# Edge-gate MLP stage: one-hot types built by a broadcast matmul and ScalarE, with the logit sums and the final gating moved from VectorE to ScalarE

A Trainium2 kernel in raw Bass, reviewed for correctness before it was run.

## The reference

~~~python
import numpy as np
import jax
import jax.numpy as jnp
def _softmax(x, axis=-1):
    return jax.nn.softmax(x, axis=axis)
def _gelu(x):
    return jax.nn.gelu(x, approximate=True)
def _silu(x):
    return jax.nn.silu(x)
def _sigmoid(x):
    return jax.nn.sigmoid(x)
def _layernorm(x, axis=-1, eps=1e-05):
    m = jnp.mean(x, axis=axis, keepdims=True)
    v = jnp.var(x, axis=axis, keepdims=True)
    return (x - m) / jnp.sqrt(v + eps)
def _scatter_add(tgt, idx, src, axis=0):
    return tgt.at[idx].add(src)
def _segment_sum(src, seg, n):
    return jax.ops.segment_sum(src, seg, n)
kernel_name = 'mk_gnn_resnorm_d4_gnn_r64_0a89d3'
def setup_inputs(seed: int=0):
    np.random.seed(seed)
    _w = jnp.asarray
    def _rec_inputs():
        import jax
        import jax.numpy as jnp
        _gk = jax.random.key(seed)
        x = -0.0001006 + 1 * jax.random.normal(jax.random.fold_in(_gk, 1), (100000, 48), jnp.float32)
        src = jax.random.randint(jax.random.fold_in(_gk, 2), (25000,), 0, 100000, jnp.int32)
        dst = jax.random.randint(jax.random.fold_in(_gk, 3), (25000,), 0, 100000, jnp.int32)
        _o = jnp.argsort(dst, stable=True)
        src = src[_o]
        dst = dst[_o]
        edge_attr_40 = jax.random.uniform(jax.random.fold_in(_gk, 13), (25000, 40), jnp.float32, 0.0, 1)
        edge_attr_48 = -4.21973e-05 + 0.999841 * jax.random.normal(jax.random.fold_in(_gk, 14), (25000, 48), jnp.float32)
        edge_weight = jax.random.uniform(jax.random.fold_in(_gk, 16), (25000,), jnp.float32, 0.0, 6.99999)
        node_type_119 = jax.random.randint(jax.random.fold_in(_gk, 17), (100000,), 0, 119, jnp.int32)
        node_vec = jax.random.uniform(jax.random.fold_in(_gk, 18), (100000,), jnp.float32, 0.0, 1.49999)
        return (x, src, dst, edge_attr_40, edge_attr_48, edge_weight, node_type_119, node_vec)
    x, src, dst, edge_attr_40, edge_attr_48, edge_weight, node_type_119, node_vec = _rec_inputs()
    def _L0_gnn_setup():
        import jax, jax.numpy as jnp
        import numpy as np
        N_NODES = 100000
        N_EDGES = 25000
        D_FEAT = 48
        key = jax.random.key(seed)
        k1, k2, k3, k4 = jax.random.split(key, 4)
        node_feat = jax.random.normal(k1, (N_NODES, D_FEAT), dtype=jnp.float32)
        edge_feat = jax.random.normal(k2, (N_EDGES, D_FEAT), dtype=jnp.float32)
        src = jax.random.randint(k3, (N_EDGES,), 0, N_NODES, dtype=jnp.int32)
        dst = jax.random.randint(k4, (N_EDGES,), 0, N_NODES, dtype=jnp.int32)
        eps = jnp.zeros((1,), dtype=jnp.float32)
        return {'node_feat': node_feat, 'edge_feat': edge_feat, 'src': src, 'dst': dst, 'eps': eps}
    _L0_gnn_all = _L0_gnn_setup()
    _L0_gnn_in = {k: v for k, v in _L0_gnn_all.items() if k in ('eps',)}
    del _L0_gnn_all
    def _L1_gnn_setup():
        import jax, jax.numpy as jnp
        import numpy as np
        N_NODES = 50000
        N_EDGES = 25000
        D_IN = 48
        D_OUT = 48
        key = jax.random.key(seed)
        k1, k2, k3, k4 = jax.random.split(key, 4)
        features = jax.random.normal(k1, (N_NODES, D_IN), dtype=jnp.float32)
        src = jax.random.randint(k2, (N_EDGES,), 0, N_NODES, dtype=jnp.int64)
        dst = jax.random.randint(k3, (N_EDGES,), 0, N_NODES, dtype=jnp.int64)
        std = np.sqrt(2.0 / (D_IN + D_OUT))
        W = jax.random.normal(k4, (D_OUT, D_IN), dtype=jnp.float32) * std
        b = jnp.zeros((D_OUT,), dtype=jnp.float32)
        return {'features': features, 'src': src, 'dst': dst, 'W': W, 'b': b}
    _L1_gnn_all = _L1_gnn_setup()
    _L1_gnn_in = {k: v for k, v in _L1_gnn_all.items() if k in ('W', 'b')}
    del _L1_gnn_all
    def _L2_gnn_setup():
        import jax, jax.numpy as jnp
        import numpy as np
        N_NODES = 100000
        N_EDGES = 25000
        IN_F = 48
        OUT_F = 48
        key = jax.random.key(seed)
        k1, k2, k3, k4 = jax.random.split(key, 4)
        x = jax.random.normal(k1, (N_NODES, IN_F), dtype=jnp.float32)
        edge_index = jax.random.randint(k2, (2, N_EDGES), 0, N_NODES, dtype=jnp.int32)
        bound = 1.0 / np.sqrt(IN_F)
        W = jax.random.uniform(k3, (OUT_F, IN_F), minval=-bound, maxval=bound, dtype=jnp.float32)
        b = jax.random.uniform(k4, (OUT_F,), minval=-bound, maxval=bound, dtype=jnp.float32)
        return {'x': x, 'edge_index': edge_index, 'W': W, 'b': b}
    _L2_gnn_all = _L2_gnn_setup()
    _L2_gnn_in = {k: v for k, v in _L2_gnn_all.items() if k in ('W', 'b')}
    del _L2_gnn_all
    def _L3_gnn_setup():
        import jax, jax.numpy as jnp
        import numpy as np
        CUTOFF = 6.0
        LN_EPS = 1e-05
        key = jax.random.key(seed)
        ks = jax.random.split(key, 16)
        N, E, H, R, NEL, G = (50000, 12500, 48, 40, 119, 32)
        inp = {'h': jax.random.normal(ks[0], (N, H), jnp.float32), 'edge_index': jax.random.randint(ks[1], (2, E), 0, N, jnp.int64), 'edge_attr': jax.random.uniform(ks[2], (E, R), jnp.float32), 'distances': jax.random.uniform(ks[3], (E,), jnp.float32) * 7.0, 'atom_z': jax.random.randint(ks[4], (N,), 0, NEL, jnp.int64), 'node_mult': jax.random.uniform(ks[5], (N,), jnp.float32) + 0.5, 'batch': jnp.zeros((N,), jnp.int64), 'W1': jax.random.normal(ks[6], (H, R), jnp.float32) / np.sqrt(R), 'b1': jax.random.normal(ks[7], (H,), jnp.float32) * 0.01, 'W2': jax.random.normal(ks[8], (H, H), jnp.float32) / np.sqrt(H), 'b2': jax.random.normal(ks[9], (H,), jnp.float32) * 0.01, 'emb': jax.random.normal(ks[10], (NEL, G), jnp.float32) * 0.01, 'adaptW': jax.random.normal(ks[11], (G, G), jnp.float32) * 0.01, 'gamma': jnp.ones((H,), jnp.float32), 'beta': jnp.zeros((H,), jnp.float32)}
        return inp
    _L3_gnn_all = _L3_gnn_setup()
    _L3_gnn_in = {k: v for k, v in _L3_gnn_all.items() if k in ('W1', 'b1', 'W2', 'b2', 'emb', 'adaptW', 'gamma', 'beta')}
    del _L3_gnn_all
    return {'x': x, 'src': src, 'dst': dst, 'edge_attr_40': edge_attr_40, 'edge_attr_48': edge_attr_48, 'edge_weight': edge_weight, 'node_type_119': node_type_119, 'node_vec': node_vec, 'L0_gnn_eps': _L0_gnn_in['eps'], 'L1_gnn_W': _L1_gnn_in['W'], 'L1_gnn_b': _L1_gnn_in['b'], 'L2_gnn_W': _L2_gnn_in['W'], 'L2_gnn_b': _L2_gnn_in['b'], 'L3_gnn_W1': _L3_gnn_in['W1'], 'L3_gnn_b1': _L3_gnn_in['b1'], 'L3_gnn_W2': _L3_gnn_in['W2'], 'L3_gnn_b2': _L3_gnn_in['b2'], 'L3_gnn_emb': _L3_gnn_in['emb'], 'L3_gnn_adaptW': _L3_gnn_in['adaptW'], 'L3_gnn_gamma': _L3_gnn_in['gamma'], 'L3_gnn_beta': _L3_gnn_in['beta']}
def reference(x, src, dst, edge_attr_40, edge_attr_48, edge_weight, node_type_119, node_vec, L0_gnn_eps, L1_gnn_W, L1_gnn_b, L2_gnn_W, L2_gnn_b, L3_gnn_W1, L3_gnn_b1, L3_gnn_W2, L3_gnn_b2, L3_gnn_emb, L3_gnn_adaptW, L3_gnn_gamma, L3_gnn_beta):
    import jax
    import jax.numpy as jnp
    def _L0_gnn_ref(node_feat, edge_feat, src, dst, eps):
        import jax, jax.numpy as jnp
        import numpy as np
        N_NODES = 100000
        N_EDGES = 25000
        D_FEAT = 48
        m = jax.nn.relu(node_feat[src] + edge_feat)
        neigh = jax.ops.segment_sum(m, dst, num_segments=N_NODES)
        return (1.0 + eps[0]) * node_feat + neigh
    def _L1_gnn_ref(features, src, dst, W, b):
        import jax, jax.numpy as jnp
        import numpy as np
        N_NODES = 50000
        N_EDGES = 25000
        D_IN = 48
        D_OUT = 48
        n = features.shape[0]
        ones = jnp.ones(src.shape[0], dtype=features.dtype)
        out_deg = jax.ops.segment_sum(ones, src, num_segments=n)
        in_deg = jax.ops.segment_sum(ones, dst, num_segments=n)
        ci = jax.lax.rsqrt(jnp.maximum(out_deg, 1.0))
        cj = jax.lax.rsqrt(jnp.maximum(in_deg, 1.0))
        msg = features[src] * ci[src][:, None]
        agg = jax.ops.segment_sum(msg, dst, num_segments=n) * cj[:, None]
        h = jnp.where(in_deg[:, None] > 0, agg, features)
        out = jax.nn.relu(h @ W.T + b)
        return out
    def _L2_gnn_ref(x, edge_index, W, b):
        import jax, jax.numpy as jnp
        import numpy as np
        N_NODES = 100000
        N_EDGES = 25000
        IN_F = 48
        OUT_F = 48
        row, col = (edge_index[0], edge_index[1])
        n = x.shape[0]
        deg = jnp.bincount(row, length=n).astype(x.dtype)
        deg_inv_sqrt = jnp.where(deg > 0, jax.lax.rsqrt(jnp.where(deg > 0, deg, 1.0)), 0.0)
        norm = deg_inv_sqrt[row] * deg_inv_sqrt[col]
        msg = norm[:, None] * x[col]
        agg = jax.ops.segment_sum(msg, row, num_segments=n)
        out = agg @ W.T + b
        return jax.nn.relu(out)
    def _L3_gnn_ref(h, edge_index, edge_attr, distances, atom_z, node_mult, batch, W1, b1, W2, b2, emb, adaptW, gamma, beta):
        import jax, jax.numpy as jnp
        import numpy as np
        CUTOFF = 6.0
        LN_EPS = 1e-05
        src, dst = (edge_index[0], edge_index[1])
        N = h.shape[0]
        gate = jax.nn.silu(edge_attr @ W1.T + b1) @ W2.T + b2
        ei = emb[atom_z[src]]
        ej = emb[atom_z[dst]]
        adapt_logit = jnp.sum(ei * (ej @ adaptW.T), axis=-1, keepdims=True)
        gate = gate + adapt_logit
        cw = jnp.where(distances < CUTOFF, 0.5 * (jnp.cos(jnp.pi * distances / CUTOFF) + 1.0), 0.0)
        mj = node_mult[dst]
        msg = gate * h[dst] * (cw * mj)[:, None]
        agg = jax.ops.segment_sum(msg, src, num_segments=N)
        tot = jax.ops.segment_sum(mj, src, num_segments=N)
        agg = agg / jnp.clip(tot, 1e-08, None)[:, None]
        x = h + agg
        mu = jnp.mean(x, axis=-1, keepdims=True)
        var = jnp.mean(jnp.square(x - mu), axis=-1, keepdims=True)
        return (x - mu) / jnp.sqrt(var + LN_EPS) * gamma + beta
    edge_index = jnp.stack([src, dst])
    batch0 = jnp.zeros((100000,), jnp.int32)
    x = _layernorm(x + _L0_gnn_ref(x, edge_attr_48, src, dst, L0_gnn_eps), axis=-1)
    x = _layernorm(x + _L1_gnn_ref(x, src, dst, L1_gnn_W, L1_gnn_b), axis=-1)
    x = _layernorm(x + _L2_gnn_ref(x, edge_index, L2_gnn_W, L2_gnn_b), axis=-1)
    x = _layernorm(x + _L3_gnn_ref(x, edge_index, edge_attr_40, edge_weight, node_type_119, node_vec, batch0, L3_gnn_W1, L3_gnn_b1, L3_gnn_W2, L3_gnn_b2, L3_gnn_emb, L3_gnn_adaptW, L3_gnn_gamma, L3_gnn_beta), axis=-1)
    return x
_drawn_inputs = setup_inputs
def setup_inputs(seed=0):
    import zlib
    import numpy as np
    out = dict(_drawn_inputs(seed))
    spreads = {'L1_gnn_b': (0.0, 0.1), 'L3_gnn_gamma': (1.0, 0.2), 'L3_gnn_beta': (0.0, 0.1)}
    factors = {'edge_attr_40': 2.785,
     'node_vec': 36.723,
     'L3_gnn_b1': 64.0,
     'L3_gnn_b2': 54.036,
     'L3_gnn_emb': 64.0,
     'L3_gnn_adaptW': 64.0}
    for name, (base, spread) in spreads.items():
        noise = np.random.default_rng([zlib.crc32(name.encode()), seed]).standard_normal(out[name].shape)
        drawn = base * np.exp(spread * noise) if base else spread * noise
        out[name] = jnp.asarray(drawn.astype(out[name].dtype))
    for name, factor in factors.items():
        out[name] = (out[name] * factor).astype(out[name].dtype)
    return out
~~~

## The kernel before

This version passed the check below.

Parts that the change does not touch are left out, as marked.

~~~python
from contextlib import ExitStack, contextmanager
import concourse.bass as bass
from concourse import mybir
P = 128
D = 48
N = 100000
CN = 784
NP = P * CN
E = 25000
CE = 196
EP = P * CE
R = 28
H = 14
NBLK = CE // R
DBLK = CN // R
PER = DBLK // NBLK
XW = 52
RW = 99
DIS, PLACE = D + 49, D + 50
A_DIM = 40
EW = 91
Z = 120
G = 32
EPS = 1e-5
SORT_C = 256
REC_PAIRS, SRC_PAIRS, LAST_PAIRS = 6, (2, 3, 4, 5), 4
SORT_P = EP // SORT_C
SKIP = float(1 << 20)
HALF_NODES = NP // 2
UP, DOWN = 256 - HALF_NODES, 65536 + 256 + HALF_NODES - 1
# ... lines 31 to 67 left out
def bass_gnn(nc, A, OUT):
    ALU, ACT, X = mybir.AluOpType, mybir.ActivationFunctionType, mybir.AxisListType.X
    ctx = ExitStack()
    with ctx:
        def sb(name, shape, dt=F32):
            return ctx.enter_context(nc.sbuf_tensor(name, shape, dt))
        def ps(name):
            return ctx.enter_context(nc.psum_tensor(name, [P, 512], F32))
        def sem(name):
            return ctx.enter_context(nc.semaphore(name))
        def dram(name, shape, dt=F32):
            return nc.dram_tensor(name, shape, dt, kind="Internal").ap()
        XA = dram("xa_table", [NP, XW])
# ... lines 81 to 83 left out
        REC = dram("edge_records", [EP, RW])
        RECB = dram("records_by_src", [EP, RW])
        H2 = dram("h2_by_src", [EP, D])
        SRC_D = dram("src_by_dst", [EP + 2], I32)
        DST_D = dram("dst_by_dst", [EP + 2], I32)
        EW_D = dram("ew_by_dst", [EP])
        EA48_D = dram("ea48_by_dst", [EP, D])
        EA40_D = dram("ea40_by_dst", [A_DIM, CE, P])
        SRT = dram("sorted_src", [P * SORT_C + 2], I32)
        def blk(table, k, w=D):
            return table.rearrange("(p c) d -> p c d", p=P)[:, bass.ds(k * R, R), 0:w]
        MG = sb("MG", [P, 1 + CE, D])
        M = MG[:, 1:1 + CE, :]
        XS = sb("XS", [P, CE, D])
        GX = sb("GX", [P, CE, RW - D])
# ... lines 99 to 168 left out
        OH = (0, 1, 0, 1, 0, 1, 2)
        ohs, ohd = (t[:, :, :, :].rearrange("p h c d -> p (h c d)")[:, 0:3 * 2 * Z].bitcast(BF16).rearrange(
            "p (k c z) -> p k c z", k=3, z=Z) for t in (du, sq))
        zbs = du[:, :, :, :].rearrange("p h c d -> p (h c d)")[:, 1700:1700 + CE // 2].bitcast(BF16)
        zbd = du[:, :, :, :].rearrange("p h c d -> p (h c d)")[:, 1800:1800 + CE // 2].bitcast(BF16)
        pos = gflat[:, 7000:7000 + SORT_C].bitcast(I32)
        aez = gflat[0:G, 6800:6800 + Z]
        pair_f = gflat[0:Z, 6400:6400 + Z]
        part_f = gflat[0:Z, 6600:6600 + Z]
        dflat = din[:, :, :].rearrange("p h w -> p (h w)")
        eaG = dflat[0:A_DIM, 0:H * P]
        eaT = [dflat[0:A_DIM, k * 512:(k + 1) * 512] for k in (0, 1, 2, 3, 0, 1, 2)]
        doflat = do[:, :, :, :].rearrange("p h c d -> p (h c d)")
        h1T = doflat[0:D + 1, 512:1024]
        va, vb = (doflat[:, 1100 + k * SORT_C:1100 + (k + 1) * SORT_C] for k in range(2))
        zT = doflat[0:Z, 0:256].bitcast(BF16)
        prod = sq[:, :, :, :].rearrange("p h c d -> p (h c d)")[:, 1700:1700 + 4 * Z].rearrange("p (c z) -> p c z", z=Z)
        gsum = doflat[:, 2400:2400 + 4 * D].rearrange("p (c d) -> p c d", d=D)
        lg = sb("lg", [P, 4])
        iotaz = sb("iotaz", [P, Z], BF16)
        restT = sb("restT", [D + 1, P])
        ew = t1[:, :]
        place = key
        cum = gflat[:, 7300:7300 + CN]
        none = gflat[:, 8100:8100 + CN]
        back = gflat[:, 0:2 * H * RW].rearrange("p (h c w) -> p h c w", h=2, w=RW)
        put4 = zd[:, :].bitcast(I32)
        psT = [ps("psT0"), ps("psT1")]
        psA, psB, psC, psG = ps("psA"), ps("psB"), ps("psC"), ps("psG")
        psO = [ps("psO0"), ps("psO1"), psA, psB, psC, psG]
        S = {n: sem(n) for n in (
            "dve", "act", "pool",
            "look", "flag", "g_ld", "g_ask", "g_turned", "g_dve", "g_pool", "g_sorted", "g_places", "g_fill",
            "g_rows", "g_trans", "g_copied", "g_ea", "g_st", "g_free",
            "consts", "edges", "ea48", "init", "spread", "returned", "pool_turns", "pe_turns",
            "hot", "counted", "deg_done", "col_ready", "xa_ld0", "xa_ld1", "xa_done",
            "ld0", "ld1", "in_free", "out_ready", "st0", "st1", "short_done",
            "centered", "squared", "var_ready", "std_ready",
            "fill0", "fill1", "ring_free", "kept", "scanned", "xs_free", "sc0", "sc1", "stage_free",
            "rows_ready", "rows_new", "idx_ready", "s_done",
            "h_ready", "trans", "hT_ready", "mm", "mm_used", "ask_act", "act_done", "ask_pe", "pe_done",
            "mlp_ld0", "mlp_ld1", "mlp_ld2", "mlp_ld3", "mlp_free", "hots", "mlp_t", "mlp_a", "mlp_o", "mlp_g",
            "mlp_used",
            "rec_ready", "rec_st", "srt_ready", "srt_st", "srt_ld",
            "rb_st0", "rb_st1", "rb_ld0", "rb_ld1", "ring_read", "h2_ready", "h2_st", "by_src")}
        FROM_DMA = ("look", "g_ld", "g_fill", "g_st", "consts", "edges", "ea48", "xa_ld0", "xa_ld1", "ld0", "ld1",
                    "st0", "st1", "fill0", "fill1", "sc0", "sc1", "mlp_ld0", "mlp_ld1", "mlp_ld2", "mlp_ld3", "rec_st",
                    "srt_st", "srt_ld", "rb_st0", "rb_st1", "rb_ld0", "rb_ld1", "h2_st")
        def views(*names):
            return [Count(S[n], 16 if n in FROM_DMA else 1) for n in names]
        block = ctx.enter_context(nc.Block())
        @block.sync
        def _(sp):
            consts, edges, ea48, look = views("consts", "edges", "ea48", "look")
            for to, of in ((dstI[:, :], A["dst"][1:EP + 1]), (t0[:, :].bitcast(I32), A["dst"][2:EP + 2])):
                sp.dma_start(to, of.rearrange("(p c) -> p c", p=P)).then_inc(look.sem, look.add())
            for to, name in ((ident[:], "ident"), (iota, "iota"), (iotaz[:], "iotaz"), (identb[:], "identb"),
                             (w1b[:], "w1b"), (w2b[:], "w2b"), (wm1[:], "wm1"), (bm1[:], "bm1"), (wm2[:], "wm2"),
                             (embT, "embT"), (adT, "adT"), (psgn[:], "psgn"), (pos, "pos")):
                sp.dma_start(to, A[name]).then_inc(consts.sem, consts.add())
            for j, name in enumerate(("b2", "gamma", "beta")):
                sp.dma_start(rows[:, j, :], A[name].broadcast_to([P, D])).then_inc(consts.sem, consts.add())
            sp.dma_start(c2e[:, :], A["eps"].broadcast_to([P, 1])).then_inc(consts.sem, consts.add())
            def sort_edges():
                g_ld, g_sorted, g_rows, g_ea, g_st = views("g_ld", "g_sorted", "g_rows", "g_ea", "g_st")
# ... lines 234 to 240 left out
                with loop(sp, CE // H, {g_rows: 1, g_ea: 1, g_st: 5}) as c:
                    cols = bass.ds(c * H, H)
                    sp.wait_ge(g_rows.sem, g_rows.up())
                    for of, table in ((A_DIM + D, SRC_D[1:EP + 1]), (A_DIM + D + 1, DST_D[1:EP + 1])):
                        sp.dma_start(table.rearrange("(p c) -> p c", p=P)[:, cols], ring[:, 0, :, of].bitcast(I32),
                                     allow_slow_non_contiguous=True).then_inc(g_st.sem, g_st.add())
                    sp.dma_start(EW_D.rearrange("(p c) -> p c", p=P)[:, cols], ring[:, 0, :, A_DIM + D + 2],
                                 allow_slow_non_contiguous=True).then_inc(g_st.sem, g_st.add())
                    sp.dma_start(EA48_D.rearrange("(p c) d -> p c d", p=P)[:, cols, :], ring[:, 0, :, 0:D]
                                 ).then_inc(g_st.sem, g_st.add())
# ... lines 251 to 465 left out
        def _(act):
# ... lines 467 to 476 left out
            def before(c, h):
# ... lines 478 to 480 left out
                nc.scalar.activation(mask[:, :, 1:H + 1],
                                     cont[:, bass.ds(c * H, H)].unsqueeze(1).broadcast_to([P, D, H]),
                                     ACT.Copy).then_inc(spread.sem, spread.add())
            def take_terms(c, h, uses=()):
                act.wait_ge(fill[h].sem, fill[h].up(H))
                for to, of in uses:
                    nc.scalar.activation(to, of, ACT.Copy).then_inc(own.sem, own.add())
                nc.scalar.activation(terms[:, h, :, 1:H + 1], ring[:, h, :, 0:D].rearrange("p c d -> p d c"), ACT.Copy
                                     ).then_inc(spread.sem, spread.add())
                act.wait_ge(own.sem, own.now())
                act.wait_ge(spread.sem, spread.now())
                act.sem_inc(S["ring_free"], 1)
                before(c, h)
            def give_back(c, h):
                act.wait_ge(scanned.sem, scanned.up())
                nc.scalar.activation(M[:, bass.ds(c * H, H), :],
                                     sums[:, h, :, 1:H + 1].rearrange("p d c -> p c d"), ACT.Copy
                                     ).then_inc(returned.sem, returned.add())
                act.wait_ge(returned.sem, returned.now())
            def take(h, uses):
                act.wait_ge(fill[h].sem, fill[h].up(H))
                for to, of in uses:
                    nc.scalar.activation(to, of, ACT.Copy).then_inc(own.sem, own.add())
                act.wait_ge(own.sem, own.now())
                act.sem_inc(S["ring_free"], 1)
                act.sem_inc(S["kept"], 1)
            def squares(units):
                for h, u in units:
                    act.wait_ge(centered.sem, centered.up())
                    nc.scalar.activation(sq[:, h, :, :], u, ACT.Square).then_inc(S["squared"], 1)
            def roots(units, scale=1.0 / D):
                for h, u in units:
                    act.wait_ge(var_ready.sem, var_ready.up())
                    nc.scalar.activation(std[:, h, :], var[:, h, :], ACT.Sqrt, bias=lneps[:, 0:1],
                                         scale=scale).then_inc(S["std_ready"], 1)
            def norm(units, scale=1.0 / D):
                squares(units)
                roots(units, scale)
# ... lines 519 to 539 left out
            def degrees(k):
                for h in range(2):
                    act.wait_ge(xld[h].sem, xld[h].up())
                    rows_of, cols = din[:, h, :].rearrange("p (c w) -> p c w", w=XW), bass.ds((k + h) * R, R)
                    nc.scalar.activation(rows_of[:, :, D + 2], cum[:, cols], ACT.Copy).then_inc(own.sem, own.add())
                    nc.scalar.activation(rows_of[:, :, D + 3], deg[:, cols], ACT.Copy).then_inc(own.sem, own.add())
                    act.wait_ge(own.sem, own.now())
                    act.sem_inc(S["col_ready"], 1)
# ... lines 548 to 571 left out
            with loop(act, NBLK, {centered: 1, var_ready: 1}) as i:
                norm([(0, su[:, :, :])])
            def short1(i, last=False):
                to_stage(M, i)
                for q in range(PER // 2):
                    ahead = not (last and q == PER // 2 - 1)
                    evacuate()
                    if ahead:
                        evacuate((0, 1))
                    squares(pair)
                    if ahead:
                        evacuate((2, 3))
                    roots(pair)
            evacuate()
            with loop(act, NBLK - 1, {stage_free: 2, rows_new: 1, centered: PER, var_ready: PER, trans: 4 * PER}) as i:
                short1(i)
            short1(NBLK - 1, True)
            function(t1[:, :], ACT.Sin)
            mt, = views("mlp_t")
            mfree = S["mlp_free"]
            def one_hots():
                act.wait_ge(mt.sem, mt.up())
                nc.scalar.activation(zT, psO[0][0:Z, 0:256].bitcast(BF16), ACT.Copy).then_inc(S["mlp_a"], 1)
            def factors(i, last=False):
                take_terms(2 * i, 0)
                for g in range(R // 4):
                    act.wait_ge(mt.sem, mt.up())
                    act.sem_inc(mfree, 1)
                    nc.scalar.activation(h1T[0:D, :], psA[0:D, :], ACT.Silu, bias=bm1[:, 0:1]).then_inc(S["mlp_a"], 1)
                    if not (last and g == R // 4 - 1):
                        one_hots()
                    if g == 2:
                        give_back(2 * i, 0)
                        take_terms(2 * i + 1, 1)
                give_back(2 * i + 1, 1)
            one_hots()
            with loop(act, NBLK - 1, {mt: 2 * R // 4, fill[0]: H, fill[1]: H, spread: 6, scanned: 2, returned: 2}) as i:
                factors(i)
            factors(NBLK - 1, True)
            function(t0[:, :])
            function(t1[:, :])
            def update():
                evacuate()
                norm(pair[:1])
            with loop(act, 4, {stage_free: 2, rows_new: 1, centered: 1, var_ready: 1, trans: 4}) as i:
                update()
                to_stage(XS, i)
            update()
            update()
            to_stage(XS, 4)
            update()
            to_stage(XS, 5)
# ... lines 624 to 627 left out
            def dense_pair():
                squares(pair)
                for h in range(2):
# ... lines 631 to 633 left out
                    nc.scalar.activation(std2[:, h, :], var[:, h, :], ACT.Sqrt, bias=eps2[:, 0:1],
                                         scale=(1.0 + EPS) / D).then_inc(own.sem, own.add())
                    act.wait_ge(own.sem, own.now())
                    act.sem_inc(S["std_ready"], 1)
                norm(pair)
            def records(c, h):
                cols = bass.ds(c * H, H)
                act.wait_ge(fill[h].sem, fill[h].up(H))
                act.dma_start(by_src[:, cols, :], ring[:, h, :, :]).then_inc(rb_st[h].sem, rb_st[h].add())
                nc.scalar.activation(nv[:, cols], ring[:, h, :, 2 * D], ACT.Copy).then_inc(own.sem, own.add())
                nc.scalar.activation(put4[:, cols], ring[:, h, :, PLACE], ACT.Copy).then_inc(own.sem, own.add())
                act.wait_ge(own.sem, own.now())
                act.sem_inc(S["ring_free"], 1)
                before(c, h)
                give_back(c, h)
            record_turn = {own: 4, scanned: 2, spread: 4, returned: 2, fill[0]: H, fill[1]: H, rb_st[0]: 1, rb_st[1]: 1}
            act.wait_ge(S["by_src"], 1)
            with loop(act, REC_PAIRS, {**record_turn, own: 8, centered: 4, var_ready: 4}) as i:
                for h in range(2):
# ... lines 653 to 658 left out
            def rows_of_src(c):
                h = c % 2
                act.wait_ge(fill[h].sem, fill[h].up(H))
                nc.scalar.activation(XS[:, c * H:(c + 1) * H, :], ring[:, h, :, 0:D], ACT.Copy
                                     ).then_inc(own.sem, own.add())
# ... lines 664 to 672 left out
            def load_back(c, h):
                act.dma_start(back[:, h, :, :], by_src[:, bass.ds(c * H, H), :]).then_inc(rb_ld[h].sem, rb_ld[h].add())
            h2_rows = H2.rearrange("(p c) d -> p c d", p=P)
            for i in range(NBLK):
                evacuate()
                cols = bass.ds(i * R, R)
                act.wait_ge(h2_ready.sem, h2_ready.up())
                act.dma_start(h2_rows[:, cols, :], M[:, cols, :]).then_inc(h2_st.sem, h2_st.add())
                if i % 2:
                    rows_of_src(i // 2)
# ... lines 683 to 685 left out
            for i in range(NBLK):
# ... lines 687 to 689 left out
                if i in SRC_PAIRS:
                    dense_pair()
            act.wait_ge(h2_st.sem, h2_st.now())
            def terms_of(c, h, last=False):
                act.wait_ge(ring_read.sem, ring_read.up())
                refill(h)
                act.sem_inc(S["ring_free"], 1)
                unit = [(h, du[:, h, 0:H, :])]
                act.wait_ge(centered.sem, centered.up())
                nc.scalar.activation(sq[:, h, 0:H, :], du[:, h, 0:H, :], ACT.Square).then_inc(S["squared"], 1)
                before(c, h)
                act.wait_ge(var_ready.sem, var_ready.up())
                nc.scalar.activation(std[:, h, 0:H], var[:, h, 0:H], ACT.Sqrt, bias=lneps[:, 0:1],
                                     scale=1.0 / D).then_inc(S["std_ready"], 1)
                give_back(c, h)
                if not last:
# ... lines 706 to 723 left out
        def _(pe):
            T = nc.tensor
# ... lines 726 to 729 left out
            def flip():
                pe.wait_ge(ask.sem, ask.up())
                T.transpose(psG[0:D + 1, 0:P], tail[:, :], ident[:, :]).then_inc(S["pe_done"], 1)
            def flip_back(at):
                pe.wait_ge(ask.sem, ask.up())
                T.transpose(psG[:, P:P + D + 1], shT[:, at:at + P], ident[0:D + 1, 0:D + 1]).then_inc(S["pe_done"], 1)
            def product(blocks, weights):
                def turn(k):
# ... lines 738 to 741 left out
                    for j in range(2 if g == 3 else 4):
                        last = T.transpose(psT[g % 2][0:96, j * P:(j + 1) * P],
                                           rows_of[:, (4 * g + j) * 96:(4 * g + j + 1) * 96], ident[:, :])
                    last.then_inc(S["trans"], 1)
                turn(0)
                turn(1)
                for k in range(4 * len(blocks)):
# ... lines 749 to 755 left out
                    for j in range(2 if g == 3 else 4):
                        last = T.matmul(psO[k % 6][:, j * 96:(j + 1) * 96], hT[0:97, g % 2, j * P:(j + 1) * P],
                                        weights[:, :], start=True, stop=True)
                    last.then_inc(S["mm"], 1)
                    if k + 2 < 4 * len(blocks):
                        turn(k + 2)
            def sort_edges():
                g_ask, g_rows, g_copied = views("g_ask", "g_rows", "g_copied")
                for n in sort_turns()[0]:
                    pe.wait_ge(g_ask.sem, g_ask.up())
                    for h in range(2):
                        last = T.transpose(psT[0][:, h * P:(h + 1) * P], (vb, va)[n][:, h * P:(h + 1) * P], ident[:, :])
                    last.then_inc(S["g_turned"], 1)
                with loop(pe, CE // H, {g_rows: 1, g_copied: H}) as c:
                    pe.wait_ge(g_rows.sem, g_rows.up())
# ... lines 771 to 779 left out
            with pe.If(unsorted != 0):
                sort_edges()
            T.matmul(psG[0:G, 0:Z], adT, embT, start=True, stop=True).then_inc(S["pe_done"], 1)
            pe.wait_ge(ask.sem, ask.up())
            T.matmul(psG[0:Z, 0:Z], embT, aez, start=True, stop=True).then_inc(S["pe_done"], 1)
            flip()
            flip()
            pe.sem_inc(S["counted"], 4)
            def count_edges(g, start, stop):
                pe.wait_ge(hot.sem, hot.up())
                for c in range(2):
                    last = T.matmul((psA, psB)[c][:, 0:CN // 2], ohp[:, g, :],
                                    ohc[:, g, c * (CN // 2):(c + 1) * (CN // 2)],
                                    start=start, stop=stop, skip_group_check=True)
                last.then_inc(S["counted"], 1)
            for g in range(4):
                count_edges(g, g == 0, False)
# ... lines 797 to 802 left out
            flip_back(0)
            for n in sort_turns()[0]:
                pe.wait_ge(ask.sem, ask.up())
                for h in range(2):
                    last = T.transpose(psT[0][:, h * P:(h + 1) * P], (vb, va)[n][:, h * P:(h + 1) * P], ident[:, :])
                last.then_inc(S["pe_done"], 1)
            flip()
            flip_back(0)
            for h in range(2):
                ld[h].n = 16 * DBLK // 2
            with loop(pe, NBLK, {ld[0]: PER // 2, ld[1]: PER // 2, hT_ready: 4 * PER, mm_used: 4 * PER}) as i:
                for _ in range(PER // 2):
                    product([(din[:, h, :], h) for h in range(2)], w1b)
            hots, ma, mused = views("hots", "mlp_a", "mlp_used")
            mld = views("mlp_ld0", "mlp_ld1", "mlp_ld2", "mlp_ld3")
            def one_hots(g):
                pe.wait_ge(hots.sem, hots.up())
                pe.sem_inc(S["pe_turns"], 1)
                for j in range(4):
                    last = T.transpose(psO[0][0:Z, 0:256].bitcast(BF16)[:, j * P:(j + 1) * P],
                                       ohs[:, OH[g], j, :], identb[:, :])
                last.then_inc(S["mlp_t"], 1)
            def factors(last_block=False):
                for g in range(R // 4):
                    bank = (psB, psC, psB, psC, psB, psC, psO[1])[g]
                    pe.wait_ge(ma.sem, ma.up())
                    pe.wait_ge(mused.sem, mused.up())
                    pe.sem_inc(S["pe_turns"], 1)
                    for j in range(4):
                        for part in range(3):
                            last = T.matmul(bank[:, j * Z:(j + 1) * Z], zT[:, j * P:(j + 1) * P], logit[:, part, :],
                                            start=part == 0, stop=part == 2)
                    last.then_inc(S["mlp_o"], 1)
                    pe.wait_ge(mld[g % 4].sem, mld[g % 4].up())
                    pe.sem_inc(S["pe_turns"], 1)
                    T.matmul(psA[0:D, :], wm1[:, :], eaT[g], start=True, stop=True).then_inc(S["mlp_t"], 1)
                    if not (last_block and g == R // 4 - 1):
                        one_hots((g + 1) % (R // 4))
                    pe.wait_ge(ma.sem, ma.up())
                    for j in range(4):
                        last = T.matmul((psG, psT[1], psG, psT[1], psG, psT[1], psT[0])[g][:, j * D:(j + 1) * D],
                                        h1T[:, j * P:(j + 1) * P], wm2[:, :], start=True, stop=True)
                    last.then_inc(S["mlp_g"], 1)
            one_hots(0)
            with loop(pe, NBLK - 1, {hots: R // 4, mld[0]: 2, mld[1]: 2, mld[2]: 2, mld[3]: 1, ma: 2 * R // 4,
                                     mused: R // 4}) as i:
                factors()
            factors(True)
            flip()
            flip_back(0)
            su_rows = su[:, :, :].rearrange("p c d -> p (c d)")
            def products(weights):
                with loop(pe, NBLK, {h_ready: 1, hT_ready: 4, mm_used: 4}) as i:
                    pe.wait_ge(h_ready.sem, h_ready.up())
                    product([(su_rows, None)], weights)
            products(w1b)
            flip()
            flip_back(1)
            flip()
            flip()
            flip_back(0)
            products(w2b)
            flip()
            flip_back(0)
        @block.vector
        def _(dve):
            V = nc.vector
            own, = views("dve")
            def one(instruction):
                instruction.then_inc(own.sem, own.add())
                dve.wait_ge(own.sem, own.now())
            def along(t, w=D):
                return t.unsqueeze(2).broadcast_to([P, t.shape[1], w])
            def down(t, n=R):
                return t.unsqueeze(1).broadcast_to([P, n, t.shape[1]])
            act_done, pe_done = views("act_done", "pe_done")
            ld, st, xld = views("ld0", "ld1"), views("st0", "st1"), views("xa_ld0", "xa_ld1")
            squared, std_ready, kept, mm, counted = views("squared", "std_ready", "kept", "mm", "counted")
            mm_used, spread, returned = views("mm_used", "spread", "returned")
            fill = views("fill0", "fill1")
            def ask_act():
                dve.sem_inc(S["ask_act"], 1)
                dve.wait_ge(act_done.sem, act_done.up())
            def ask_pe():
                dve.sem_inc(S["ask_pe"], 1)
                dve.wait_ge(pe_done.sem, pe_done.up())
            V.memset(hT[:, :, :], 1.0).then_inc(own.sem, own.add())
            V.memset(lneps[:, :], EPS).then_inc(own.sem, own.add())
            V.memset(eps2[:, :], EPS * EPS).then_inc(own.sem, own.add())
            V.memset(zero1[:, :], 0.0).then_inc(own.sem, own.add())
            V.memset(mask[:, :, 0:1], 0.0).then_inc(own.sem, own.add())
            V.memset(MG[:, 0:1, :], 0.0).then_inc(own.sem, own.add())
            dve.wait_ge(S["consts"], 16 * 17)
            one(V.tensor_scalar(c2e[:, :], c2e[:, :], 2.0, None, ALU.add))
            one(V.tensor_scalar(rows[:, 0, :], rows[:, 0, :], 0.0, None, ALU.max))
            one(V.tensor_reduce(mu[:, 0, 0:1], rows[:, 0, :], X, ALU.add))
            one(V.scalar_tensor_tensor(rbc[:, :], mu[:, 0, 0:1].broadcast_to([P, D]), -1.0 / D, rows[:, 0, :],
                                       ALU.mult, ALU.add))
            dve.sem_inc(S["init"], 1)
            dve.sem_inc(mm_used.sem, mm_used.up(2))
            dve.sem_inc(S["in_free"], 2)
            dve.wait_ge(S["look"], 32)
            V.tensor_copy(key[:, :], dstI[:, :]).then_inc(own.sem, own.add())
            one(V.tensor_copy(keyn[:, :], t0[:, :].bitcast(I32)))
            one(V.tensor_tensor(end[:, :], key[:, :], keyn[:, :], ALU.is_gt))
            one(V.tensor_reduce(carry[:, 0:1], end[:, :], X, ALU.add))
            one(V.tensor_copy(tail[:, :], carry[:, 0:1].broadcast_to([P, D + 1])))
            ask_pe()
            one(V.tensor_reduce(carry[0:1, 1:2], psG[0:1, 0:P], X, ALU.add))
# ... lines 912 to 1094 left out
            def carried(cols, mask=pre, n=R):
                one(V.tensor_tensor(su[:, :, :], along(mask[:, cols]), down(carry[:, 0:D]), ALU.mult))
                one(V.tensor_tensor(M[:, cols, :], M[:, cols, :], su[:, :, :], ALU.add))
            def norm(units, factor=None, free=False, stores=False, keep=None):
                for h, x, u, out in units:
                    V.tensor_reduce(mu[:, h, :], x, X, ALU.add).then_inc(own.sem, own.add())
# ... lines 1101 to 1104 left out
                for h, x, u, out in units:
                    dve.wait_ge(squared.sem, squared.up())
                    if free:
                        dve.sem_inc(S["in_free"], 1)
                    V.tensor_reduce(var[:, h, :], sq[:, h, :, :], X, ALU.add).then_inc(S["var_ready"], 1)
                for h, x, u, out in units:
                    dve.wait_ge(std_ready.sem, std_ready.up())
# ... lines 1112 to 1115 left out
                for h, x, u, out in units:
                    if stores:
                        dve.wait_ge(st[h].sem, st[h].now())
                    if factor is None:
                        V.tensor_tensor(out, u, along(srs[:, h, :]), ALU.mult).then_inc(own.sem, own.add())
                    else:
                        V.scalar_tensor_tensor(out, u, factor, along(srs[:, h, :]), ALU.mult, ALU.mult
# ... lines 1123 to 1125 left out
            DU = [du[:, h, :, :] for h in range(2)]
            DO = [do[:, h, :, :] for h in range(2)]
# ... lines 1128 to 1173 left out
                        st[h].n += 16
                    dve.sem_inc(S["out_ready"], 2)
            for h in range(2):
                dve.wait_ge(st[h].sem, st[h].now())
            V.tensor_copy(zbs, zs[:, :]).then_inc(own.sem, own.add())
            V.tensor_copy(zbd, zd[:, :]).then_inc(own.sem, own.add())
            V.memset(h1T, 1.0).then_inc(own.sem, own.add())
            one(V.tensor_scalar(t0[:, :], ew[:, :], 6.0, 0.5, ALU.is_lt, ALU.mult))
            one(V.tensor_scalar(t1[:, :], ew[:, :], 0.0, 6.0, ALU.max, ALU.min))
            one(V.tensor_scalar(t1[:, :], t1[:, :], -3.14159265358979 / 6, 3.14159265358979 / 2, ALU.mult, ALU.add))
            ask_act()
            one(V.scalar_tensor_tensor(t1[:, :], t1[:, :], 1.0, t0[:, :], ALU.add, ALU.mult))
            one(V.tensor_tensor(t1[:, :], t1[:, :], nv[:, :], ALU.mult))
            dve.sem_inc(S["mlp_free"], 3)
            dve.sem_inc(S["mlp_used"], 2)
            mo, mg = views("mlp_o", "mlp_g")
            def one_hots(slot, g):
                for oh, types in ((ohs, zbs), (ohd, zbd)):
                    V.tensor_tensor(oh[:, OH[g], :, :], down(iotaz[:, :], 4), along(types[:, bass.ds(slot, 4)], Z),
                                    ALU.is_equal).then_inc(own.sem, own.add())
                dve.wait_ge(own.sem, own.now())
                dve.sem_inc(S["hots"], 1)
            def factors(i, last=False):
                for g in range(R // 4):
                    if not (last and g == R // 4 - 1):
                        one_hots(i * R + 4 * (g + 1), (g + 1) % (R // 4))
                    if g in (0, 4):
                        summed(g // 4)
                    c4 = bass.ds(i * R + 4 * g, 4)
                    dve.wait_ge(mo.sem, mo.up())
                    one(V.tensor_tensor(prod, (psB, psC, psB, psC, psB, psC, psO[1])[g][:, 0:4 * Z].rearrange(
                        "p (c z) -> p c z", z=Z), ohd[:, OH[g], :, :], ALU.mult))
                    one(V.tensor_reduce(lg[:, :], prod, X, ALU.add))
                    dve.wait_ge(mg.sem, mg.up())
                    one(V.tensor_tensor(gsum, (psG, psT[1], psG, psT[1], psG, psT[1], psT[0])[g][:, 0:4 * D].rearrange(
                        "p (c d) -> p c d", d=D), along(lg[:, :]), ALU.add))
                    dve.sem_inc(S["mlp_used"], 1)
                    one(V.tensor_tensor(GX[:, c4, 0:D], gsum, along(t1[:, c4]), ALU.mult))
            one_hots(0, 0)
            with loop(dve, NBLK - 1, {own: 6 * R // 4, mo: R // 4, mg: R // 4, spread: 6}) as i:
                factors(i)
            factors(NBLK - 1, True)
            dve.wait_ge(returned.sem, returned.up(2 * NBLK))
            carries(False)
            one(V.tensor_scalar(t0[:, :], cnt[:, :], 1.0, None, ALU.max))
            dve.sem_inc(S["srt_ready"], 1)
            ask_act()
            one(V.reciprocal(t0[:, :], t0[:, :]))
            one(V.tensor_scalar(t1[:, :], dg[:, :], 1.0, None, ALU.max))
            ask_act()
            one(V.reciprocal(t1[:, :], t1[:, :]))
            one(V.tensor_scalar(dg[:, :], dg[:, :], 1.0, None, ALU.min))
            one(V.tensor_tensor(t1[:, :], t1[:, :], dg[:, :], ALU.mult))
            with loop(dve, NBLK, {own: 2 + 1 + NORM1, mm: 4, mm_used: 4, squared: 1, std_ready: 1}) as i:
                cols = bass.ds(i * R, R)
# ... lines 1229 to 1235 left out
            one(V.tensor_tensor(M, XS[:, :, :], along(end[:, :]), ALU.mult))
            V.tensor_copy(GX[:, :, D], nv[:, :]).then_inc(own.sem, own.add())
            V.tensor_copy(GX[:, :, DIS - D], t1[:, :]).then_inc(own.sem, own.add())
            one(V.tensor_copy(GX[:, :, PLACE - D], place[:, :]))
            dve.sem_inc(S["rec_ready"], 1)
# ... lines 1241 to 1274 left out
            def dense_pair():
                for h in range(2):
                    dve.wait_ge(ld[h].sem, ld[h].up())
                    V.tensor_tensor(DU[h], wide(h, D), down(rbc[:, :]), ALU.add).then_inc(S["centered"], 1)
                for h in range(2):
                    dve.wait_ge(squared.sem, squared.up())
                    dve.sem_inc(S["in_free"], 1)
                    V.tensor_reduce(var[:, h, :], sq[:, h, :, :], X, ALU.add).then_inc(S["var_ready"], 1)
                for h in range(2):
                    dve.wait_ge(std_ready.sem, std_ready.up())
# ... lines 1285 to 1287 left out
                for h in range(2):
                    V.tensor_tensor(DU[h], DU[h], along(srs[:, h, :]), ALU.mult).then_inc(own.sem, own.add())
                    one(V.tensor_tensor(sr2[:, h, :], sr2[:, h, :], std[:, h, :], ALU.mult))
                for h in range(2):
# ... lines 1292 to 1298 left out
                for h in range(2):
                    V.tensor_tensor(DU[h], DU[h], down(rows[:, 2, :]), ALU.add).then_inc(own.sem, own.add())
                dve.wait_ge(own.sem, own.now())
                norm(pair, stores=True)
# ... lines 1303 to 1305 left out
            def records(h):
                dve.wait_ge(fill[h].sem, fill[h].up(H))
                V.tensor_tensor(terms[:, h, :, 1:H + 1].rearrange("p d c -> p c d"), ring[:, h, :, 0:D],
                                along(ring[:, h, :, DIS]), ALU.mult).then_inc(S["ring_read"], 1)
                dve.wait_ge(S["ring_read"], ring_read.up())
                summed(h, 2)
            ring_read, = views("ring_read")
# ... lines 1313 to 1315 left out
            PAIR = 4 + 4 + 2 + 2 + 2 + NORM2
# ... lines 1317 to 1394 left out
def kernel(**inputs):
# ... lines 1396 to 1430 left out
    arrays = {
# ... lines 1432 to 1437 left out
        "iota": np.tile(np.arange(CN, dtype=np.int16), (P, 1)),
        "iotaz": np.tile(np.arange(Z), (P, 1)).astype(ml_dtypes.bfloat16),
# ... lines 1440 to 1450 left out
    aps = {k: nc.dram_tensor(f"in_{k}", a.shape, mybir.dt.from_np(a.dtype), kind="ExternalInput").ap()
           for k, a in arrays.items()}
    out = nc.dram_tensor("out", [NP, D], F32, kind="ExternalOutput").ap()
# ... lines 1454 to 1457 left out
~~~

## The change

The change takes work off VectorE in the edge-gate loop. The source-type one-hot is no longer built by a compare and four transposes. TensorE multiplies a broadcast column of types by the identity, which puts each edge's type on all 120 partitions, and ScalarE forms relu(1 - |type - z|). ScalarE also sums the masked logits through its accumulator output and applies `t1 * (gate + logit)` as one scale-and-bias activation straight from PSUM, leaving VectorE the destination-type one-hot, the mask product and two four-column operations per group.

~~~diff
--- before.py
+++ after.py
@@ -181,11 +181,14 @@
         doflat = do[:, :, :, :].rearrange("p h c d -> p (h c d)")
         h1T = doflat[0:D + 1, 512:1024]
         va, vb = (doflat[:, 1100 + k * SORT_C:1100 + (k + 1) * SORT_C] for k in range(2))
         zT = doflat[0:Z, 0:256].bitcast(BF16)
+        away = sq[:, :, :, :].rearrange("p h c d -> p (h c d)")[0:Z, 2200:2200 + 256].bitcast(BF16)
         prod = sq[:, :, :, :].rearrange("p h c d -> p (h c d)")[:, 1700:1700 + 4 * Z].rearrange("p (c z) -> p c z", z=Z)
         gsum = doflat[:, 2400:2400 + 4 * D].rearrange("p (c d) -> p c d", d=D)
-        lg = sb("lg", [P, 4])
+        lg = sb("lg", [P, 12])
+        place_z = sb("place_z", [P, 1])
+        zT_one = sb("zT_one", [P, 1])
         iotaz = sb("iotaz", [P, Z], BF16)
         restT = sb("restT", [D + 1, P])
         ew = t1[:, :]
         place = key
@@ -209,9 +212,9 @@
             "h_ready", "trans", "hT_ready", "mm", "mm_used", "ask_act", "act_done", "ask_pe", "pe_done",
             "mlp_ld0", "mlp_ld1", "mlp_ld2", "mlp_ld3", "mlp_free", "hots", "mlp_t", "mlp_a", "mlp_o", "mlp_g",
             "mlp_used",
             "rec_ready", "rec_st", "srt_ready", "srt_st", "srt_ld",
-            "rb_st0", "rb_st1", "rb_ld0", "rb_ld1", "ring_read", "h2_ready", "h2_st", "by_src")}
+            "rb_st0", "rb_st1", "rb_ld0", "rb_ld1", "ring_read", "h2_ready", "h2_st", "by_src", "mlp_p", "mlp_l", "mlp_x")}
         FROM_DMA = ("look", "g_ld", "g_fill", "g_st", "consts", "edges", "ea48", "xa_ld0", "xa_ld1", "ld0", "ld1",
                     "st0", "st1", "fill0", "fill1", "sc0", "sc1", "mlp_ld0", "mlp_ld1", "mlp_ld2", "mlp_ld3", "rec_st",
                     "srt_st", "srt_ld", "rb_st0", "rb_st1", "rb_ld0", "rb_ld1", "h2_st")
         def views(*names):
@@ -588,25 +591,45 @@
             short1(NBLK - 1, True)
             function(t1[:, :], ACT.Sin)
             mt, = views("mlp_t")
             mfree = S["mlp_free"]
+            mp, mx, mg = views("mlp_p", "mlp_x", "mlp_g")
             def one_hots():
                 act.wait_ge(mt.sem, mt.up())
-                nc.scalar.activation(zT, psO[0][0:Z, 0:256].bitcast(BF16), ACT.Copy).then_inc(S["mlp_a"], 1)
+                nc.scalar.activation(away, psO[0][0:Z, :], ACT.Abs, bias=place_z[0:Z, 0:1]).then_inc(own.sem, own.add())
+                act.wait_ge(own.sem, own.now())
+                nc.scalar.activation(zT, away, ACT.Relu, bias=zT_one[0:Z, 0:1], scale=-1.0).then_inc(S["mlp_a"], 1)
+            def gates(i, g):
+                act.wait_ge(mp.sem, mp.up())
+                for j in range(4):
+                    nc.scalar.activation(prod[:, j, :], prod[:, j, :], ACT.Copy, accum_out=lg[:, j:j + 1]
+                                         ).then_inc(own.sem, own.add())
+                act.wait_ge(own.sem, own.now())
+                act.sem_inc(S["mlp_l"], 1)
+                act.wait_ge(mx.sem, mx.up())
+                act.wait_ge(mg.sem, mg.up())
+                for j in range(4):
+                    nc.scalar.activation(GX[:, bass.ds(i * R + 4 * g + j, 1), 0:D].rearrange("p c d -> p (c d)"),
+                                         (psG, psT[1], psG, psT[1], psG, psT[1], psT[0])[g][:, j * D:(j + 1) * D],
+                                         ACT.Identity, bias=lg[:, 4 + j:5 + j], scale=lg[:, 8 + j:9 + j]
+                                         ).then_inc(own.sem, own.add())
+                act.wait_ge(own.sem, own.now())
+                act.sem_inc(S["mlp_used"], 1)
             def factors(i, last=False):
                 take_terms(2 * i, 0)
                 for g in range(R // 4):
                     act.wait_ge(mt.sem, mt.up())
                     act.sem_inc(mfree, 1)
                     nc.scalar.activation(h1T[0:D, :], psA[0:D, :], ACT.Silu, bias=bm1[:, 0:1]).then_inc(S["mlp_a"], 1)
                     if not (last and g == R // 4 - 1):
                         one_hots()
+                    gates(i, g)
                     if g == 2:
                         give_back(2 * i, 0)
                         take_terms(2 * i + 1, 1)
                 give_back(2 * i + 1, 1)
             one_hots()
-            with loop(act, NBLK - 1, {mt: 2 * R // 4, fill[0]: H, fill[1]: H, spread: 6, scanned: 2, returned: 2}) as i:
+            with loop(act, NBLK - 1, {own: 9 * R // 4, mp: R // 4, mx: R // 4, mg: R // 4, mt: 2 * R // 4, fill[0]: H, fill[1]: H, spread: 6, scanned: 2, returned: 2}) as i:
                 factors(i)
             factors(NBLK - 1, True)
             function(t0[:, :])
             function(t1[:, :])
@@ -814,16 +837,14 @@
                 for _ in range(PER // 2):
                     product([(din[:, h, :], h) for h in range(2)], w1b)
             hots, ma, mused = views("hots", "mlp_a", "mlp_used")
             mld = views("mlp_ld0", "mlp_ld1", "mlp_ld2", "mlp_ld3")
-            def one_hots(g):
-                pe.wait_ge(hots.sem, hots.up())
-                pe.sem_inc(S["pe_turns"], 1)
+            def one_hots(slot):
                 for j in range(4):
-                    last = T.transpose(psO[0][0:Z, 0:256].bitcast(BF16)[:, j * P:(j + 1) * P],
-                                       ohs[:, OH[g], j, :], identb[:, :])
+                    last = T.matmul(psO[0][0:Z, j * P:(j + 1) * P], zbs[:, bass.ds(slot + j, 1)].broadcast_to([P, Z]),
+                                    identb[:, :], start=True, stop=True)
                 last.then_inc(S["mlp_t"], 1)
-            def factors(last_block=False):
+            def factors(i, last_block=False):
                 for g in range(R // 4):
                     bank = (psB, psC, psB, psC, psB, psC, psO[1])[g]
                     pe.wait_ge(ma.sem, ma.up())
                     pe.wait_ge(mused.sem, mused.up())
@@ -836,19 +857,20 @@
                     pe.wait_ge(mld[g % 4].sem, mld[g % 4].up())
                     pe.sem_inc(S["pe_turns"], 1)
                     T.matmul(psA[0:D, :], wm1[:, :], eaT[g], start=True, stop=True).then_inc(S["mlp_t"], 1)
                     if not (last_block and g == R // 4 - 1):
-                        one_hots((g + 1) % (R // 4))
+                        one_hots(i * R + 4 * (g + 1))
                     pe.wait_ge(ma.sem, ma.up())
                     for j in range(4):
                         last = T.matmul((psG, psT[1], psG, psT[1], psG, psT[1], psT[0])[g][:, j * D:(j + 1) * D],
                                         h1T[:, j * P:(j + 1) * P], wm2[:, :], start=True, stop=True)
                     last.then_inc(S["mlp_g"], 1)
+            pe.wait_ge(hots.sem, hots.up())
             one_hots(0)
-            with loop(pe, NBLK - 1, {hots: R // 4, mld[0]: 2, mld[1]: 2, mld[2]: 2, mld[3]: 1, ma: 2 * R // 4,
+            with loop(pe, NBLK - 1, {mld[0]: 2, mld[1]: 2, mld[2]: 2, mld[3]: 1, ma: 2 * R // 4,
                                      mused: R // 4}) as i:
-                factors()
-            factors(True)
+                factors(i)
+            factors(NBLK - 1, True)
             flip()
             flip_back(0)
             su_rows = su[:, :, :].rearrange("p c d -> p (c d)")
             def products(weights):
@@ -892,8 +914,10 @@
             V.memset(zero1[:, :], 0.0).then_inc(own.sem, own.add())
             V.memset(mask[:, :, 0:1], 0.0).then_inc(own.sem, own.add())
             V.memset(MG[:, 0:1, :], 0.0).then_inc(own.sem, own.add())
             dve.wait_ge(S["consts"], 16 * 17)
+            V.memset(zT_one[:, :], 1.0).then_inc(own.sem, own.add())
+            one(V.tensor_scalar(place_z[:, :], pos[:, 0:1], -1.0 / SORT_C, None, ALU.mult))
             one(V.tensor_scalar(c2e[:, :], c2e[:, :], 2.0, None, ALU.add))
             one(V.tensor_scalar(rows[:, 0, :], rows[:, 0, :], 0.0, None, ALU.max))
             one(V.tensor_reduce(mu[:, 0, 0:1], rows[:, 0, :], X, ALU.add))
             one(V.scalar_tensor_tensor(rbc[:, :], mu[:, 0, 0:1].broadcast_to([P, D]), -1.0 / D, rows[:, 0, :],
@@ -1185,33 +1209,28 @@
             one(V.scalar_tensor_tensor(t1[:, :], t1[:, :], 1.0, t0[:, :], ALU.add, ALU.mult))
             one(V.tensor_tensor(t1[:, :], t1[:, :], nv[:, :], ALU.mult))
             dve.sem_inc(S["mlp_free"], 3)
             dve.sem_inc(S["mlp_used"], 2)
-            mo, mg = views("mlp_o", "mlp_g")
+            dve.sem_inc(S["hots"], 1)
+            mo, ml = views("mlp_o", "mlp_l")
             def one_hots(slot, g):
-                for oh, types in ((ohs, zbs), (ohd, zbd)):
-                    V.tensor_tensor(oh[:, OH[g], :, :], down(iotaz[:, :], 4), along(types[:, bass.ds(slot, 4)], Z),
-                                    ALU.is_equal).then_inc(own.sem, own.add())
-                dve.wait_ge(own.sem, own.now())
-                dve.sem_inc(S["hots"], 1)
+                one(V.tensor_tensor(ohd[:, OH[g], :, :], down(iotaz[:, :], 4), along(zbd[:, bass.ds(slot, 4)], Z),
+                                    ALU.is_equal))
             def factors(i, last=False):
                 for g in range(R // 4):
                     if not (last and g == R // 4 - 1):
                         one_hots(i * R + 4 * (g + 1), (g + 1) % (R // 4))
                     if g in (0, 4):
                         summed(g // 4)
                     c4 = bass.ds(i * R + 4 * g, 4)
                     dve.wait_ge(mo.sem, mo.up())
-                    one(V.tensor_tensor(prod, (psB, psC, psB, psC, psB, psC, psO[1])[g][:, 0:4 * Z].rearrange(
-                        "p (c z) -> p c z", z=Z), ohd[:, OH[g], :, :], ALU.mult))
-                    one(V.tensor_reduce(lg[:, :], prod, X, ALU.add))
-                    dve.wait_ge(mg.sem, mg.up())
-                    one(V.tensor_tensor(gsum, (psG, psT[1], psG, psT[1], psG, psT[1], psT[0])[g][:, 0:4 * D].rearrange(
-                        "p (c d) -> p c d", d=D), along(lg[:, :]), ALU.add))
-                    dve.sem_inc(S["mlp_used"], 1)
-                    one(V.tensor_tensor(GX[:, c4, 0:D], gsum, along(t1[:, c4]), ALU.mult))
+                    V.tensor_tensor(prod, (psB, psC, psB, psC, psB, psC, psO[1])[g][:, 0:4 * Z].rearrange(
+                        "p (c z) -> p c z", z=Z), ohd[:, OH[g], :, :], ALU.mult).then_inc(S["mlp_p"], 1)
+                    dve.wait_ge(ml.sem, ml.up())
+                    one(V.tensor_copy(lg[:, 8:12], t1[:, c4]))
+                    V.tensor_tensor(lg[:, 4:8], lg[:, 0:4], lg[:, 8:12], ALU.mult).then_inc(S["mlp_x"], 1)
             one_hots(0, 0)
-            with loop(dve, NBLK - 1, {own: 6 * R // 4, mo: R // 4, mg: R // 4, spread: 6}) as i:
+            with loop(dve, NBLK - 1, {own: 2 * R // 4, mo: R // 4, ml: R // 4, spread: 6}) as i:
                 factors(i)
             factors(NBLK - 1, True)
             dve.wait_ge(returned.sem, returned.up(2 * NBLK))
             carries(False)
~~~

## The check

The check is the build for the chip, then a run in the instruction-level simulator with its race detector on. The run must end, and the outputs must be finite and agree with the reference within bounds. The ways it can end:

A. it passes
B. a data race: two accesses to the same memory (SBUF, PSUM or DRAM) that nothing orders, a PSUM bank conflict among them
C. a semaphore race: a wait that different increments can meet, or an increment or clear that is not ordered with a wait and can change what the wait sees
D. deadlock or hang: instructions wait on each other for ever, whether the build finds the cycle, the simulator stops, or the run times out
E. NaN or inf turns up in an output or on the way
F. wrong values: finite, but they differ from the reference by more than the check allows
G. a read of memory that was never written or still holds another tile's data, or an access out of bounds
H. the build refuses the kernel: no space, an operand or instruction that the hardware rules do not allow, or a check of the builder such as low-precision accumulation
I. the chip stops the program with an error

## The review, before the run

**One-hot values.** `T.matmul(psO[0][0:Z, ...], zbs[:, bass.ds(slot + j, 1)].broadcast_to([P, Z]), identb...)` gives out[z, p] = zbs[p, slot+j]. Types up to 119 are exact in bf16, as is |type - z|, so `Relu` with scale -1 and bias 1 yields exactly 0 or 1. A NaN type would now spread through the product with the identity. Types come from gathered table rows whose features feed later sums, so they should be finite. The largest slot is 6*28 + 24 + 3 = 195, inside CE = 196.

**`place_z`.** It is `pos[:, 0:1] * (-1/256)`. This equals -p only if `pos` is row-major, p*256 + c. The definition is not visible; the [P, SORT_C] shape supports that reading. The int32 read follows the wait on all 17 constant loads.

**`psO[0]`.** Four 128-column outputs fill the bank exactly. PE rewrites it for g+1 after waiting `ma` for zT(g). That increment follows the `own` wait covering ACT's read of the bank.

**`zT` and `away`.** ACT rewrites zT after `mt` from one-hot g+1, which follows the logit matmuls that read zT. `away` occupies sq 2200:2456; prod ends at 2180, ohd at 720, and sq appears to hold 2688 floats. The next `away` write is ordered after its last read through mlp_a, PE and mlp_t.

**`prod` and `lg`.** DVE writes prod and increments mlp_p. ACT reduces in place, waits `own`, then increments mlp_l, and DVE waits `ml` before going on. DVE writes lg[8:12] under `one`, then lg[4:8] with mlp_x, which ACT waits for. DVE's next lg writes need ml(g+1), which ACT raises only after finishing gates(g). ACT's next accumulator writes come after mx(g).

**PSUM gate and logit banks.** `mlp_used` starts at 2, so PE group g starts after gates(g-2). That covers psB/psC reads by DVE (through mp) and psG/psT[1] reads by ACT. Group 6 uses psO[1] and psT[0], and the next reuse of psB/psG is three groups after group 4. The increments move from DVE to ACT, but DVE's initial 2 precede `hots`, hence every ACT increment.

**`zbs` lifetime.** Its write is covered by `own` before the single `hots` increment. PE waits `hots` once, outside the loop, and it has been removed from the loop table. Later writes to du come after DVE's wait on `returned`, hence after PE's last read.

**GX.** The last `give_back` follows gates(6)'s `own` wait. DVE then waits `returned.up(2 * NBLK)`, so `rec_ready` still covers the columns ACT wrote, and the later `flip` into psG is also ordered.

**Counts.**
- ACT `own`: per group 1 (`away`) + 4 + 4 = 9, times 7 = 63 = `9 * R // 4`.
- ACT mp, mx, mg: 7 each; mt: 14.
- DVE `own`: 2 per group, 14; ml: 7. `summed` adds none, since the old 6 per group was accounted for in full.
- PE: ma 14, mused 7.

**Deadlock.** ACT in gates(g) needs DVE's prod and PE's second product. PE needs silu(g), already issued, and gates(g-2). DVE's `summed` at groups 0 and 4 needs take_terms, issued before group 0 and after group 2. `give_back` comes after the matching sums. There is no cycle. One `pe_turns` increment per group disappears; no visible instruction waits on that semaphore.

**Algebra.** Identity with scale t1 and bias lg*t1 equals t1*(gate + lg).

**Build.** The merge of a one-long `c` dimension with row step 51 and `d` = 48 in `.rearrange("p c d -> p (c d)")` must be accepted. PE takes a register-held stationary address, and ACT gains 28 dynamic outputs per trip. SBUF grows by 40 bytes of payload per partition in an evidently tight layout. There are 94 semaphores against the 256 on the core, of which some are reserved.

**Least trust.** The hidden layout of `pos`, then the size-one rearrange and the accumulator output's completion being covered by `.then_inc`.

A 0.72, B 0.05, C 0.03, D 0.03, E 0.02, F 0.06, G 0.02, H 0.06, I 0.01

Forecast: A

## The result

The version passed the check. It also gave the right result on a Trainium2 chip.

## Which parts matter

Each of these was run through the same check:

- the change without its part at lines 818 to 840 (from `def one_hots(g):`) of the kernel before: was refused by the build ("ValueError: Cannot take boolean of RuntimeValue at compile time! Try & or | instead /   line 1475, in kernel: bass_gnn(nc, aps, out) /   line 746, in bass_gnn: @block.tensor")
- the change without its part at lines 1189 to 1213 (from `mo, mg = views("mlp_o", "mlp_g")`) of the kernel before: was refused by the build ("AssertionError: tensor_reduce output free size mismatch: expected 4 elements per partition for axis=X, but output has 12 elements. Input shape: (128, 4, 120), output shape: (128, 12) /   line 1478, in kernel: bass_gnn(nc, aps, out) /   line 889, in bass_gnn: @block.vector")

## Why

The change holds because every handover that moved between engines received its own counted order, and because the new one-hot arithmetic stays exact.

**Arithmetic.** With the identity as moving operand, `zbs[:, bass.ds(slot + j, 1)].broadcast_to([P, Z])` places the type of edge column p in every row z of `psO[0]`. `place_z` is `pos[:, 0:1]` times `-1.0 / SORT_C`. SORT_C is 256, a power of two, so the scaling is exact. The pass agrees with `place_z` being -p; the line that fills `pos` is left out. Types and differences up to 119 fit bf16, so `away` is an exact integer and the Relu gives 0 or 1. The final activation computes `t1*gate + lg*t1`, the old product written out.

**`psO[0]`.** The four matmuls all carry `start=True` in one bank. Each is complete in itself, and the Trainium skill's page "PSUM — Partial Sum Buffer" says that such a start clears status bits and not data, so the earlier columns survive. TensorE rewrites the bank for g+1 only after `pe.wait_ge(ma.sem, ma.up())` for zT(g). That increment comes after ScalarE has waited on `own` for its read of the bank.

**`prod` and `lg`.** VectorE writes `prod` and raises `mlp_p`. ScalarE sums it, waits on `own`, then raises `mlp_l`. VectorE reads `lg[:, 0:4]` and writes `lg[:, 4:12]` only after `ml`. ScalarE reads those columns only after `mx`. VectorE's next write to `lg` needs `ml` of the next group, which ScalarE raises after the `own` wait that ends `gates(g)`. Without the `own` wait before `act.sem_inc(S["mlp_l"], 1)`, VectorE could read sums not yet written (not run).

**Gate and logit banks.** `mlp_used` starts at 2 and now rises at the end of `gates`. TensorE's group g therefore starts after `gates(g-2)`. That covers ScalarE's read of the gate bank, and through `mp` also VectorE's read of the logit bank. The `ma` wait for zT(g) gives the same order a second time: ScalarE builds zT(g) after `gates(g-2)`, behind an `own` wait in `one_hots` that also counts that group's gate activations. Raising `mlp_used` before the last `own` wait would therefore leave the order resting on `ma` alone (not run).

**Counts.** ScalarE's `own` rises by 1 for `away`, 4 for the sums and 4 for the gates, so 9 per group and 63 per trip, as `9 * R // 4` says. VectorE's `own` rises by 2 per group, 14 per trip, as `2 * R // 4` says. `mp`, `mx`, `mg` and `ml` rise by 7 each. The `loop` helper is left out; if it only advances the counts by the table, an entry that is too small could let a later trip's wait pass early (not run).

**`zbs`.** It is written once, ordered before the single `hots` increment, and TensorE waits for that once before the first matmul that reads it. Removing `hots` from the loop table matches this.

**Runs with a part left out.** Both were refused by the build, so they say nothing about the ordering. In the first, the old `def factors(last_block=False)` is called as `factors(i)`, so `not (last_block and ...)` asks for the truth of a loop register. In the second, the old `V.tensor_reduce(lg[:, :], prod, X, ALU.add)` meets the 12-column `lg`. They show only that the parts share a signature and a tile width.

The pass and the right result on the chip show, for these runs, that the accumulator column was ready when read and that the layouts agree. They do not say whether the new loop is faster, nor which waits could be dropped.

## On a chip

A simulator pass alone leaves open whether the chip's activation tables return exact 0 and 1 and whether the accumulator output has landed when its semaphore rises; the run on Trainium2 gave the right result, so neither failed there by enough to show. The Trainium skill's page "ScalarE: Activation LUTs" supports the first: identity, relu and abs have a 1 ULP budget and appear in every set, while a function missing from the active set gives wrong values with no fault. No timing was shown.

## The review in hindsight

The forecast was right. The step that decided it was following each moved handover to a counted wait: `mlp_used` to `gates(g-2)`, `lg` through `ml` and `mx`, and the nine `own` increments per group against `9 * R // 4`. The count of 94 semaphores and the 40 added bytes also hold.

One point was thinner than it could be. The review lists the four 128-column outputs in `psO[0]` as filling the bank, but does not say why four `start=True` matmuls in one bank leave each other's data alone. The visible code answers it: each is a single complete matmul, and nothing accumulates across them.

The three places named as least trusted were the layout of `pos`, the size-one rearrange and the accumulator's completion. All three turned out sound; the first depends on a line that is left out.

## What to carry to other kernels

When a step of a loop moves to another engine, recount the per-trip semaphore table of every engine involved, and check that the increment freeing a bank now comes after the new reader has finished. Give an accumulator column a completed wait before another instruction reads it: the Trainium skill's page "VectorE: DVE Perf Modes" reports stale reads of a ScalarE accumulator output used as the next instruction's scale with no semaphore between. When a helper's arguments or a scratch tile's width change, look at every caller and every user: both runs with a part left out were refused by the build for exactly that.
